# A change to a kernel

A Trainium2 kernel in raw Bass. Each change is traced through the code before it is run; then its result is given, and at the end why.

## The inputs

The reference program's inputs, by name, type and shape:

~~~text
x: float32 [8, 112, 256]
ctx_1024: float32 [8, 375, 256]
mask_Bx1xSxS2_ik1: int32 [8, 1, 112, 375]
L0_attn_Wa_w: float32 [256, 256]
L0_attn_Wa_b: float32 [256]
L0_attn_Wb_w: float32 [256, 256]
L0_attn_Wb_b: float32 [256]
L0_attn_Wo_w: float32 [256, 256]
L0_attn_Wo_b: float32 [256]
L0_attn_C_w: float32 [256, 256]
L0_attn_C_b: float32 [256]
L0_attn_ln_g: float32 [256]
L0_attn_ln_b: float32 [256]
L0_attn_f1_w: float32 [1024, 256]
L0_attn_f1_b: float32 [1024]
L0_attn_f2_w: float32 [256, 1024]
L0_attn_f2_b: float32 [256]
L0_attn_p_w: float32 [256, 256]
L0_attn_p_b: float32 [256]
L0_attn_head_weights: float32 [16]
L0_xattn_Wq: float32 [256, 256]
L0_xattn_bq: float32 [256]
L0_xattn_Wk: float32 [256, 256]
L0_xattn_bk: float32 [256]
L0_xattn_Wv: float32 [256, 256]
L0_xattn_bv: float32 [256]
L0_ffn_w_router: float32 [256, 8]
L0_ffn_w_gating: float32 [256, 8]
L0_ffn_w_gate: float32 [8, 256, 1024]
L0_ffn_w_up: float32 [8, 256, 1024]
L0_ffn_w_down: float32 [8, 1024, 256]
~~~

## The kernel

This version passes the check below. Parts that the changes do not touch are left out, as marked.

~~~python
import concourse.bass as bass
from concourse import mybir
from contextlib import ExitStack
F32 = mybir.dt.float32
F32R = mybir.dt.float32r
I32 = mybir.dt.int32
ALU = mybir.AluOpType
ACT = mybir.ActivationFunctionType
AX = mybir.AxisListType
B, S, D = 8, 112, 256
SK = 375
H, DH = 16, 16
P = 128
KB = D // P
T = B * S
HALF = T // 2
BH = B // 2
FF = 1024
NF = FF // P
E = 8
KT, NK = 125, 3
HH = H // KB
HG = 4
NG = H // HG
GP = HG * DH
MR = S + HH
VW = DH + 1
RING = 4
LEAD = RING - 1
LN_EPS = 1e-5
MASKED = -1e30
W_A, W_B, W_O, W_C, W_P, W_Q, W_K, W_V = range(8)
# ... lines 33 to 40 stand in the diff
        def sb(name, shape, dt=F32, to=ctx):
            return to.enter_context(nc.sbuf_tensor(name, shape, dt))
# ... lines 43 to 49 stand in the diff
        wsq = sb("wsq", [P, 8, KB, D])
        wrt = sb("wrt", [P, KB, 2 * E])
        stats = sb("stats", [S, 4, B, 6])
        mv = sb("mv", [S, 4, B, 2])
        var = sb("var", [S, 4, B])
# ... lines 55 to 60 stand in the diff
        qhi, qlo = qhl[:, 0, :, :], qhl[:, 1, :, :]
        ident = consts[:, 0:P]
        headmask = consts[:, P:P + HG]
        rowmask = consts[:, P + HG:P + HG + HH]
# ... lines 65 to 105 stand in the diff
        x3T = sb("x3T", [P, KB, T], to=three)
        x3hi = sb("x3hi", [P, KB, T], F32R, to=three)
        x3lo = sb("x3lo", [P, KB, T], F32R, to=three)
        lg = sb("lg", [S, B, 2, E], to=three)
# ... lines 110 to 121 left out
        in_x = [sem(f"in_x{n}") for n in range(2)]
        in_consts, in_rows, in_ab, in_oc, in_pq, in_kv, in_router = map(
            sem, ("in_consts", "in_rows", "in_ab", "in_oc", "in_pq", "in_kv", "in_router"))
        in_ff = [sem(f"in_ff{n}") for n in range(2)]
        in_ctx = [sem(f"in_ctx{n}") for n in range(2)]
        in_mask = [sem(f"in_mask{n}") for n in range(2)]
        in_w = [sem(f"in_w{n}") for n in range(2)]
        out_cw, in_cw, out_done = sem("out_cw"), sem("in_cw"), sem("out_done")
        var_ready, rstd_ready, norm_ready = sem("var_ready"), sem("rstd_ready"), sem("norm_ready")
        dve_step = sem("dve_step")
# ... lines 132 to 139 stand in the diff
            sem("p_done"), sem("x1_ready"), sem("q_done"), sem("q_float"), sem("q_ready"))
        kv_done, khi_ready, kv_out, mb_ready, mb_some = (
            sem("kv_done"), sem("khi_ready"), sem("kv_out"), sem("mb_ready"), sem("mb_some"))
        qboth_ready, qb_ready, s_done, max_ready = (
            sem("qboth_ready"), sem("qb_ready"), sem("s_done"), sem("max_ready"))
        maxT_done, maxT_out, weighed_ready = sem("maxT_done"), sem("maxT_out"), sem("weighed_ready")
        st_done, exp_done, pv_done, o_out, o_step = (
            sem("st_done"), sem("exp_done"), sem("pv_done"), sem("o_out"), sem("o_step"))
        att_consts = sem("att_consts")
        passed = sem("passed")
        x3_float, x3_split, lg_done, soft_exp, lg_ready, cw_ready, cwT_done, cwT_ready = map(
            sem, ("x3_float", "x3_split", "lg_done", "soft_exp", "lg_ready", "cw_ready", "cwT_done", "cwT_ready"))
        w_hi, w_lo, g_done, u_done, silu_ready, h_float, hhi_ready, h_split = map(
            sem, ("w_hi", "w_lo", "g_done", "u_done", "silu_ready", "h_float", "hhi_ready", "h_split"))
        chunk_used, y_out, acc_done, fin_done, fin_out = map(
            sem, ("chunk_used", "y_out", "acc_done", "fin_done", "fin_out"))
# ... lines 156 to 160 left out
        def at(eng, s, count):
            eng.wait_ge(s, count + started(s))
        def at_all(eng, *counts):
            for s, n in counts:
                at(eng, s, n)
                eng.sem_inc(passed, 1)
        def begin(eng, *sems):
            for s in sems:
                eng.sem_inc(s, started(s))
        def half(b):
            return slice(b * HALF, (b + 1) * HALF)
        def seq(b):
            return slice(b * S, (b + 1) * S)
        def pair(n):
            return bank[:, n:n + 2, 0:HALF]
# ... lines 176 to 186 left out
        def chunk(w, r, what):
            part = w[:, r, what * 2 * P:(what + 1) * 2 * P]
# ... lines 189 to 191 left out
        def _(sp):
            xv = x.rearrange("s (n b) d -> n s b d", n=2)
            sp.dma_start(xs[:, 0:BH, :], xv[0]).then_inc(in_x[0], 16)
            sp.dma_start(consts[:, :], constants).then_inc(in_consts, 16)
            sp.dma_start(cols[:, :], columns).then_inc(in_consts, 16)
            sp.dma_start(xs[:, BH:B, :], xv[1]).then_inc(in_x[1], 16)
            sp.dma_start(wsq[:, W_A:W_B + 1, :, :], square[:, W_A:W_B + 1, :, :]).then_inc(in_ab, 16)
            sp.dma_start(wsq[:, W_O:W_C + 1, :, :], square[:, W_O:W_C + 1, :, :]).then_inc(in_oc, 16)
            sp.dma_start(rowv[:, :, :], rows.rearrange("r d -> (r d)").partition_broadcast(KT)
# ... lines 201 to 209 stand in the diff
                sp.dma_start(raw_part(s, 0), gate_v[e, :, :, f]).then_inc(in_w[s], 16)
                sp.dma_start(raw_part(s, 1), up_v[e, :, :, f]).then_inc(in_w[s], 16)
                sp.dma_start(raw_part(s, 2), down_v[e, :, n, :]).then_inc(in_w[s], 16)
# ... lines 213 to 225 stand in the diff
                    load_batch(2 * i + 2 + s, s)
            with sp.Fori(1, E) as e:
                for s in range(2):
                    at_all(sp, (w_hi, 8 * (e - 1) + 4 * s + 4), (w_lo, 8 * (e - 1) + 4 * s + 4))
                    load_experts(e, s)
            ov = out.rearrange("b s d -> s b d")
            for n in range(4):
                sp.wait_ge(fin_out, n + 1)
                sp.dma_start(ov[:, 2 * n:2 * n + 2, :], xs[:, 2 * n:2 * n + 2, :]).then_inc(out_done, 16)
            sp.wait_ge(out_done, 64)
        @block.gpsimd
        def _(pool):
# ... lines 238 to 243 left out
            link(pool.memset(nhalf[:, :], -0.5))
            def rsqrt(ln, h):
                pool.wait_ge(var_ready, 2 * ln + h + 1)
                bs = slice(h * BH, (h + 1) * BH)
# ... lines 248 to 268 stand in the diff
                    at(pool, st_done, 6 * (b - 1) + 3 * (k + 1))
                for i in range(2):
                    heads = slice(i * HG, (i + 1) * HG)
                    v = smaxT[:, k, :].unsqueeze(1).to_broadcast([MR, HG, S])
# ... lines 273 to 278 stand in the diff
                at(pool, st_done, 6 * (b - 1) + 3)
                spread(b + 1, 1 - s, 0)
                weigh_rows(b, 1)
# ... lines 282 to 289 left out
            def split_low(e, n):
                at(pool, w_hi, 8 * e + n + 1)
                for what in range(3):
                    ins = pool.tensor_tensor(chunk(wlo, n % RING, what), raw_chunk(n // 4, n % 4, what),
                                             chunk(whi, n % RING, what).bitcast(F32), ALU.subtract)
                ins.then_inc(w_lo, 1)
            def accumulate(e):
                for m in range(KB):
                    at(pool, y_out, KB * e + m + 1)
                    at(pool, acc_done, KB * e + m)
                    pool.tensor_tensor(acc[:, m, :], acc[:, m, :], yw[:, m, :], ALU.add).then_inc(acc_done, 1)
# ... lines 301 to 322 left out
        def _(act):
            begin(act, exp_done, maxT_out, silu_ready)
            def turn_out(n, dst):
                act.wait_ge(turned, n + 1)
                act.activation(dst, pair(TB[n]), ACT.Copy).then_inc(turned_out, 1)
# ... lines 328 to 330 left out
            for h in range(2):
                for m in range(KB):
                    act.wait_ge(ab_done, 4 * h + m + 1)
                    act.activation(aT[:, m, half(h)], bank[:, 2 + m, 0:HALF], ACT.Tanh,
                                   bias=cols[:, C_A + m:C_A + m + 1]).then_inc(a_ready, 1)
            for n, hi in enumerate((w1hi, w2hi)):
# ... lines 337 to 353 stand in the diff
            def first_both(b):
                for rows in (slice(0, GP), slice(GP, P)):
                    for i in range(2):
                        own = slice(i * GP, (i + 1) * GP)
# ... lines 358 to 370 stand in the diff
                act.activation(smaxT[:, k, :], bank[0:MR, 7, 0:S], ACT.Copy)\
                   .then_inc(maxT_out, 1)
            def exps(b, u):
                k, t = u // NK, u % NK
                at(act, st_done, 6 * b + u + 1)
# ... lines 376 to 386 stand in the diff
                exps(b, 0)
                if more:
                    both(b + 1)
# ... lines 390 to 444 left out
        def _(dve):
            count = [0]
            def did(ins):
                count[0] += 1
                ins.then_inc(dve_step, 1)
            def sync():
                dve.wait_ge(dve_step, count[0])
            begin(dve, kv_out, max_ready, o_out, h_float, h_split, y_out)
            def statistics(ln, h, src):
                bs = range(h * BH, (h + 1) * BH)
                for b in bs:
                    did(dve.bn_stats(stats[:, ln, b, :], src[:, b, :]))
                sync()
                for b in bs:
                    did(dve.bn_aggr(mv[:, ln, b, :], stats[:, ln, b, :]))
                sync()
                dve.tensor_scalar(var[:, ln, bs.start:bs.stop], mv[:, ln, bs.start:bs.stop, 1], LN_EPS, None,
                                  ALU.add).then_inc(var_ready, 1)
            def normalize(ln, h, src, dst):
                dve.wait_ge(rstd_ready, 2 * ln + h + 1)
                for b in range(h * BH, (h + 1) * BH):
                    did(dve.tensor_scalar(dst[:, b, :], src[:, b, :], mv[:, ln, b, 0:1], rstd[:, ln, b:b + 1],
                                          ALU.subtract, ALU.mult))
                sync()
            for h in range(2):
                dve.wait_ge(in_x[h], 16)
                statistics(0, h, xs)
                normalize(0, h, xs, xn)
# ... lines 473 to 481 stand in the diff
                    dve.tensor_scalar(bT[:, m, half(h)], bank[:, 4 + m, 0:HALF], cols[:, C_B + m:C_B + m + 1], None,
                                      ALU.add).then_inc(b_ready, 1)
                for m in range(KB):
                    dve.wait_ge(a_ready, 2 * h + m + 1)
                    first = aT[:, m, half(h)].rearrange("p (b t) -> p b t", b=BH)[:, :, 0:1]
                    did(dve.memset(first, 0.0))
                    sync()
# ... lines 489 to 571 stand in the diff
                    at(dve, st_done, 6 * (b - 1))
                dve.tensor_scalar(mbias[0:S, s, 0:SK], mask_in[:, s, :], 0.0, MASKED, ALU.is_equal, ALU.mult)\
                   .then_inc(mb_ready, 1)
                dve.wait_ge(mb_ready, b + 1)
                dve.tensor_reduce(some[:, s, :], mbias[0:S, s, 0:SK].bitcast(F32), AX.X, ALU.max).then_inc(mb_some, 1)
# ... lines 577 to 587 left out
            def output(b, s):
                at(dve, pv_done, 2 * b + 2)
                o = bank[0:S, 6, 0:H * VW].rearrange("s (h v) -> s h v", h=H)
                dve.reciprocal(orec[:, :], o[:, :, DH]).then_inc(o_step, 1)
                dve.wait_ge(o_step, 3 * b + 1)
                dve.tensor_scalar(osum[:, :], orec[:, :], some[:, s, :], None, ALU.mult).then_inc(o_step, 1)
                dve.wait_ge(o_step, 3 * b + 2)
                dve.tensor_tensor(att[:, :, :], o[:, :, 0:DH], osum[:, :].unsqueeze(2).to_broadcast([S, H, DH]),
                                  ALU.mult).then_inc(o_step, 1)
# ... lines 597 to 610 stand in the diff
                for h in (8, 10, 12, 14):
                    row_max(b, s, h)
                if before:
# ... lines 614 to 632 left out
            for h in range(2):
                statistics(3, h, xs)
                normalize(3, h, xs, x3)
                dve.sem_inc(norm_ready, 1)
            for h in range(2):
                dve.wait_ge(turned_out, 6 + h + 1)
                did(dve.tensor_copy(x3hi[:, :, half(h)], x3T[:, :, half(h)]))
                sync()
                dve.tensor_tensor(x3lo[:, :, half(h)], x3T[:, :, half(h)], x3hi[:, :, half(h)].bitcast(F32),
                                  ALU.subtract).then_inc(x3_split, 1)
# ... lines 643 to 669 left out
            def hidden(e, n):
# ... lines 671 to 674 left out
                dve.tensor_tensor(hid[:, :].rearrange("p (h t) -> p h t", h=2), pair(2),
                                  sg[:, n % 2, :].rearrange("p (h t) -> p h t", h=2), ALU.mult).then_inc(h_float, 1)
# ... lines 677 to 680 left out
                dve.tensor_tensor(hlo[:, n % 2, :], hid[:, :], hhi[:, n % 2, :].bitcast(F32),
                                  ALU.subtract).then_inc(h_split, 1)
            def weigh(e, first=False):
                at(dve, chunk_used, 8 * e + 8)
                for m in range(KB):
                    if not first:
                        at(dve, acc_done, KB * (e - 1) + m + 1)
                    dve.tensor_tensor(yw[:, m, :].rearrange("p (h t) -> p h t", h=2), pair(4 + 2 * m),
                                      cwb[:, bass.ds(e, 1), :].rearrange("p o (h t) -> p (o h) t", h=2),
                                      ALU.mult).then_inc(y_out, 1)
# ... lines 691 to 698 left out
            for n in range(4):
                dve.wait_ge(fin_done, n + 1)
                dve.tensor_tensor(xs[:, 2 * n:2 * n + 2, :], bank[0:S, n, :].rearrange("s (b d) -> s b d", b=2),
                                  xs[:, 2 * n:2 * n + 2, :], ALU.add).then_inc(fin_out, 1)
        @block.tensor
        def _(pe):
            begin(pe, st_done, pv_done, maxT_done, chunk_used)
            mm = pe.matmul
            def turn(n, src, h):
                for k in range(KB):
                    for b in range(BH):
                        ins = pe.transpose(bank[:, TB[n] + k, b * S:(b + 1) * S],
                                           src[:, h * BH + b, k * P:(k + 1) * P], ident[0:S, 0:S])
                ins.then_inc(turned, 1)
# ... lines 713 to 720 stand in the diff
                pe.wait_ge(turned_out, h + 1)
                for j, w in enumerate((W_A, W_B)):
                    for m in range(KB):
                        if h:
                            pe.wait_ge((a_ready, b_ready)[j], m + 1)
                        for k in range(KB):
                            ins = mm(bank[:, 2 + 2 * j + m, 0:HALF], wsq[:, w, k, m * P:(m + 1) * P],
                                     nT[:, k, half(h)], start=k == 0, stop=k == KB - 1)
                        ins.then_inc(ab_done, 1)
# ... lines 730 to 735 stand in the diff
                        for k in range(KB):
                            ins = mm(o, src[:, k, seq(h * BH + b)], wsq[:, w, k, :],
# ... lines 738 to 746 stand in the diff
                    i = 0
                    for whi_, wlo_, mhi, mlo in ps:
                        for w, m in ((whi_, mhi), (whi_, mlo), (wlo_, mhi)):
# ... lines 750 to 819 stand in the diff
                at(pe, kv_out, 5 * b + 5 + (k == 1 and not last))
                pe.transpose(bank[0:MR, 7, 0:S], smax[:, k, :], ident[0:S, 0:S])\
                  .then_inc(maxT_done, 1)
            def scores_t(b, s, u, i):
                k, t = u // NK, u % NK
                if i == 0:
                    at(pe, exp_done, 6 * b + u - 1)
                    if t == 0:
                        at(pe, qb_ready, 8 * b + 4 * k + 4)
# ... lines 829 to 836 stand in the diff
                         weighed[:, k, i * HG:(i + 1) * HG, :].rearrange("p h t -> p (h t)"), start=False, stop=True)
                if i:
                    ins.then_inc(st_done, 1)
            def weighted(b, s, k, heads):
# ... lines 841 to 845 left out
                for j in heads:
                    h = k * HH + j
                    for t in range(NK):
                        ins = mm(bank[0:S, 6, h * VW:(h + 1) * VW], prob[:, k, t, j * S:(j + 1) * S],
# ... lines 850 to 864 stand in the diff
                    score(b, s, h + 1)
                def next_pair(h):
                    if more:
# ... lines 868 to 987 left out
def kernel(**inputs):
# ... lines 989 to 997 left out
    square = np.stack([in_blocks(w.T) for w in (
# ... lines 999 to 1028 left out
~~~

## The check

Each version is built for the chip and then run in the instruction-level simulator with its race detector on. The run must end, and the outputs must be finite and agree with the reference within bounds. A version can fail by a data race, a semaphore race, a deadlock, NaN or inf, wrong values, a read of memory that it has not written, or a refusal by the build. The simulator fills memory that was never written with NaN and refuses most reads of bytes that still belong to an earlier tile.

## Change 1, to the kernel above

~~~diff
--- before.py
+++ after.py
@@ -33,8 +33,12 @@
 C_A, C_B, C_Q, C_K, C_F1, C_F2 = 0, 2, 4, 6, 8, 16
 R_C, R_O, R_HEAD, R_G, R_B, R_P, R_V = range(7)
 GATE_SCALE = 10.0 / (1.0 + 1.4901161193847656e-08)
-TB = (0, 0, 2, 4, 4, 6, 0, 2)
-ZB = (6, 0)
+TB = (0, 6, 4, 2, 6, 4, 0, 2)
+ZB, FB, PB, QB = (0, 2), (4, 2), (4, 2), (4, 2)
+BESIDE = (2 * B * D + 4 * KB * T + BH * D + D + 6 * HALF + NF * D
+          - (KB * HH * S + KB * NK * HH * S + 2 * NG * HG * S + 2 * H + H * DH
+             + 2 * (SK + 1) + KB * MR + 2 * SK + KB * S))
+LAG = 2
 def decoder_layer(nc, x, context, mask, square, ff1, ff2, columns, rows, router, gate, up, down, constants, out):
     ctx = ExitStack()
     with ctx:
@@ -43,7 +47,6 @@
         def sem(name):
             return ctx.enter_context(nc.semaphore(name))
         xs = sb("xs", [S, B, D])
-        xpb = sb("xpb", [S, B, D])
         consts = sb("consts", [P, P + HG + HH])
         cols = sb("cols", [P, 18])
         rowv = sb("rowv", [KT, 7, D])
@@ -55,6 +58,11 @@
         rstd = sb("rstd", [S, 4, B])
         nhalf = sb("nhalf", [S, B])
         raw = sb("raw", [P, 2, 12 * D])
+        ffw = ctx.enter_context(ExitStack())
+        w1hi = sb("w1hi", [P, 2, KB * FF // 2], F32R, to=ffw)
+        w1lo = sb("w1lo", [P, 2, KB * FF // 2], F32R, to=ffw)
+        w2hi = sb("w2hi", [P, 2, NF // 2 * D], F32R, to=ffw)
+        ffw.close()
         whi = sb("whi", [P, RING, 6 * P], F32R)
         wlo = sb("wlo", [P, RING, 6 * P], F32R)
         qhl = sb("qhl", [P, 2, KB, T], F32R)
@@ -65,41 +73,43 @@
         cw_dram = nc.dram_tensor("cw_dram", (E, T), F32, kind="Internal").ap()
         bank = ctx.enter_context(nc.psum_tensor("bank", [P, 8, 512], F32))
         one = ctx.enter_context(ExitStack())
+        zt = sb("zt", [S, B, D], to=one)
         xn = sb("xn", [S, B, D], to=one)
-        zt = sb("zt", [S, B, D], to=one)
         nT = sb("nT", [P, KB, T], to=one)
         aT = sb("aT", [P, KB, T], to=one)
         bT = sb("bT", [P, KB, T], to=one)
         hT = sb("hT", [P, KB, T], to=one)
+        uT, qf = aT, bT
+        uhi, ulo = qhi, qlo
+        zb = sb("zb", [S, BH, D], to=one)
         bsum = sb("bsum", [S, D], to=one)
-        uT, qf = aT, bT
-        fT = sb("fT", [P, 2, T], to=one)
-        fhi = sb("fhi", [P, 2, T], F32R, to=one)
-        flo = sb("flo", [P, 2, T], F32R, to=one)
-        w1hi = sb("w1hi", [P, 2, KB * FF // 2], F32R, to=one)
-        w1lo = sb("w1lo", [P, 2, KB * FF // 2], F32R, to=one)
-        w2hi = sb("w2hi", [P, 2, NF // 2 * D], F32R, to=one)
+        fT = sb("fT", [P, 2, HALF], to=one)
+        fhi = sb("fhi", [P, 2, HALF], F32R, to=one)
+        flo = sb("flo", [P, 2, HALF], F32R, to=one)
         w2lo = sb("w2lo", [P, 2, NF // 2 * D], F32R, to=one)
-        uhi, ulo = qhi, qlo
         one.close()
         two = ctx.enter_context(ExitStack())
+        weighed = sb("weighed", [MR, KB, HH, S], F32R, to=two)
+        prob = sb("prob", [KT, KB, NK, HH * S], to=two)
+        qb = [[], []]
+        for part in ("high", "low"):
+            qb[1].append(sb(f"qb1_{part}", [P, NG, HG, S], F32R, to=two))
+        osum = sb("osum", [S, H], to=two)
+        orec = sb("orec", [S, H], to=two)
+        att = sb("att", [S, H, DH], to=two)
+        mbias = sb("mbias", [MR, 2, SK + 1], F32R, to=two)
+        smax = sb("smax", [S, KB, MR], to=two)
+        scored = sb("scored", [S, 2, SK], to=two)
+        smaxT = sb("smaxT", [MR, KB, S], to=two)
+        sb("beside", [P, BESIDE], to=two)
+        for part in ("high", "low"):
+            qb[0].append(sb(f"qb0_{part}", [P, NG, HG, S], F32R, to=two))
         cxt = sb("cxt", [P, 2, KB, SK], to=two)
         keys = sb("keys", [P, 2, NG, SK + 1], F32R, to=two)
         qboth = sb("qboth", [P, 2, NG, S], to=two)
-        qbh = sb("qbh", [P, 2, NG, HG, S], F32R, to=two)
-        qbl = sb("qbl", [P, 2, NG, HG, S], F32R, to=two)
         vs = sb("vs", [KT, 2, NK, H, VW], to=two)
         mask_in = sb("mask_in", [S, 2, SK], I32, to=two)
-        mbias = sb("mbias", [MR, 2, SK + 1], F32R, to=two)
         some = sb("some", [S, 2, 1], to=two)
-        smax = sb("smax", [S, KB, MR], to=two)
-        scored = sb("scored", [S, 2, SK], to=two)
-        smaxT = sb("smaxT", [MR, KB, S], to=two)
-        weighed = sb("weighed", [MR, KB, HH, S], F32R, to=two)
-        prob = sb("prob", [KT, KB, NK, HH * S], to=two)
-        osum = sb("osum", [S, H], to=two)
-        orec = sb("orec", [S, H], to=two)
-        att = sb("att", [S, H, DH], to=two)
         two.close()
         three = ctx.enter_context(ExitStack())
         x3 = sb("x3", [S, B, D], to=three)
@@ -132,8 +142,9 @@
         pool_step = sem("pool_step")
         turned, turned_out = sem("turned"), sem("turned_out")
         ab_done, a_ready, b_ready, h_ready = sem("ab_done"), sem("a_ready"), sem("b_ready"), sem("h_ready")
-        z_done, u_ready = sem("z_done"), sem("u_ready")
+        z_done, z_ready, zb_ready, u_ready = sem("z_done"), sem("z_ready"), sem("zb_ready"), sem("u_ready")
         ffw_hi, ffw_lo, u_split = sem("ffw_hi"), sem("ffw_lo"), sem("u_split")
+        fhi_ready = sem("fhi_ready")
         f1_done, gelu_ready, f_split, f2_done, v_ready = (
             sem("f1_done"), sem("gelu_ready"), sem("f_split"), sem("f2_done"), sem("v_ready"))
         p_done, x1_ready, q_done, q_float, q_ready = (
@@ -201,9 +212,7 @@
                          .rearrange("s (r d) -> s r d", r=7)).then_inc(in_rows, 16)
             sp.dma_start(raw[:, 0, 0:KB * FF], ff1.rearrange("p k f -> p (k f)")).then_inc(in_ff[0], 16)
             sp.dma_start(raw[:, 1, 0:NF * D], ff2.rearrange("p n d -> p (n d)")).then_inc(in_ff[1], 16)
-            sp.dma_start(wsq[:, W_P:W_Q + 1, :, :], square[:, W_P:W_Q + 1, :, :]).then_inc(in_pq, 16)
             sp.dma_start(wsq[:, W_K:W_V + 1, :, :], square[:, W_K:W_V + 1, :, :]).then_inc(in_kv, 16)
-            sp.dma_start(wrt[:, :, :], router).then_inc(in_router, 16)
             def load_experts(e, s):
                 f = slice(s * FF // 2, (s + 1) * FF // 2)
                 n = slice(s * NF // 2, (s + 1) * NF // 2)
@@ -213,13 +222,14 @@
             def load_batch(b, s):
                 sp.dma_start(cxt[:, s, :, :], context[b]).then_inc(in_ctx[s], 16)
                 sp.dma_start(mask_in[:, s, :], mask[b]).then_inc(in_mask[s], 16)
+            load_batch(0, 0)
+            sp.dma_start(wsq[:, W_P:W_Q + 1, :, :], square[:, W_P:W_Q + 1, :, :]).then_inc(in_pq, 16)
+            load_batch(1, 1)
+            sp.dma_start(wrt[:, :, :], router).then_inc(in_router, 16)
             sp.wait_ge(ffw_hi, 4)
             sp.wait_ge(ffw_lo, 4)
             load_experts(0, 0)
             load_experts(0, 1)
-            sp.wait_ge(q_ready, 2)
-            load_batch(0, 0)
-            load_batch(1, 1)
             with sp.Fori(0, 3) as i:
                 for s in range(2):
                     at_all(sp, (kv_done, 5 * (2 * i + s) + 5), (mb_ready, 2 * i + s + 1))
@@ -248,21 +258,41 @@
                 pool.tensor_tensor(rstd[:, ln, bs], var[:, ln, bs], nhalf[:, bs], ALU.pow).then_inc(rstd_ready, 1)
             rsqrt(0, 0)
             rsqrt(0, 1)
-            for n, (hi, lo) in enumerate(((w1hi, w1lo), (w2hi, w2lo))):
-                for c in range(2):
-                    pool.wait_ge(ffw_hi, 2 * n + c + 1)
-                    src = raw[:, n, c * FF:(c + 1) * FF]
-                    pool.tensor_tensor(lo[:, c, :], src, hi[:, c, :].bitcast(F32), ALU.subtract).then_inc(ffw_lo, 1)
-            for ln in (1, 2):
-                rsqrt(ln, 0)
-                rsqrt(ln, 1)
+            def weight_low(n, c):
+                hi, lo = ((w1hi, w1lo), (w2hi, w2lo))[n]
+                pool.wait_ge(ffw_hi, 2 * n + c + 1)
+                pool.tensor_tensor(lo[:, c, :], raw[:, n, c * FF:(c + 1) * FF], hi[:, c, :].bitcast(F32),
+                                   ALU.subtract).then_inc(ffw_lo, 1)
+            def add_ln_b(h):
+                pool.wait_ge(z_ready, h + 1)
+                if h:
+                    pool.wait_ge(u_ready, h)
+                pool.tensor_tensor(zb[:, :, :], zt[:, h * BH:(h + 1) * BH, :],
+                                   rowv[0:S, R_B, :].unsqueeze(1).to_broadcast([S, BH, D]), ALU.add)\
+                    .then_inc(zb_ready, 1)
+            def hidden_low(f):
+                pool.wait_ge(fhi_ready, f + 1)
+                pool.tensor_tensor(flo[:, f % 2, :], fT[:, f % 2, :], fhi[:, f % 2, :].bitcast(F32),
+                                   ALU.subtract).then_inc(f_split, 1)
+            weight_low(0, 0)
+            weight_low(0, 1)
+            weight_low(1, 0)
+            add_ln_b(0)
+            rsqrt(1, 0)
+            weight_low(1, 1)
+            add_ln_b(1)
+            rsqrt(1, 1)
+            for f in range(2 * NF):
+                hidden_low(f)
+                if f == NF + 4:
+                    rsqrt(2, 0)
             def spread(b, s, k):
                 pool.wait_ge(qboth_ready, b + 1)
-                for part, dst in enumerate((qbh, qbl)):
+                for part, dst in enumerate(qb[s]):
                     for g in (2 * k, 2 * k + 1):
                         q = qboth[:, part, g, :].unsqueeze(1).to_broadcast([P, HG, S])
                         m = headmask.unsqueeze(2).to_broadcast([P, HG, S])
-                        pool.tensor_tensor(dst[:, s, g, :, :], q, m, ALU.mult).then_inc(qb_ready, 1)
+                        pool.tensor_tensor(dst[:, g, :, :], q, m, ALU.mult).then_inc(qb_ready, 1)
             def weigh_rows(b, k, first=False):
                 at(pool, maxT_out, 2 * b + k + 1)
                 if not first:
@@ -273,6 +303,7 @@
                     m = rowmask[0:MR, heads].unsqueeze(2).to_broadcast([MR, HG, S])
                     pool.tensor_tensor(weighed[:, k, heads, :], v, m, ALU.mult).then_inc(weighed_ready, 1)
             spread(0, 0, 0)
+            rsqrt(2, 1)
             spread(0, 0, 1)
             weigh_rows(0, 0, True)
             def attend(b, s):
@@ -337,17 +368,34 @@
                 act.wait_ge(in_ff[n], 16)
                 for c in range(2):
                     act.activation(hi[:, c, :], raw[:, n, c * FF:(c + 1) * FF], ACT.Copy).then_inc(ffw_hi, 1)
+            def key_high(b, s, k, kbank=7):
+                act.wait_ge(kv_done, 5 * b + k + 1)
+                for i in range(2):
+                    own = slice(i * GP, (i + 1) * GP)
+                    ins = act.activation(keys[own, s, 2 * k + i, 0:SK], bank[own, kbank, 0:SK], ACT.Identity,
+                                         bias=cols[own, C_K + k:C_K + k + 1])
+                ins.then_inc(khi_ready, 1)
+            key_high(0, 0, 0)
             act.wait_ge(h_ready, 4)
             turn_out(2, uT[:, :, half(0)])
-            turn_out(3, uT[:, :, half(1)])
-            for n in range(NF):
-                act.wait_ge(f1_done, n + 1)
-                if n >= 2:
-                    act.wait_ge(f_split, 2 * (n - 1))
-                act.activation(fT[:, n % 2, :].rearrange("p (h t) -> p h t", h=2), pair(2 * (n % 2)), ACT.Gelu,
+            key_high(0, 0, 1, 6)
+            def hidden_high(f):
+                n = f % NF
+                act.wait_ge(f1_done, f + 1)
+                if f >= 2:
+                    act.wait_ge(f_split, f - 1)
+                act.activation(fT[:, f % 2, :], bank[:, f % 2, 0:HALF], ACT.Gelu,
                                bias=cols[:, C_F1 + n:C_F1 + n + 1]).then_inc(gelu_ready, 1)
-            turn_out(4, nT[:, :, half(0)])
-            turn_out(5, nT[:, :, half(1)])
+                act.wait_ge(gelu_ready, f + 1)
+                if f >= 2:
+                    act.wait_ge(f2_done, f - 1)
+                act.activation(fhi[:, f % 2, :], fT[:, f % 2, :], ACT.Copy).then_inc(fhi_ready, 1)
+            for f in range(2 * NF):
+                hidden_high(f)
+                if f == 5:
+                    turn_out(3, uT[:, :, half(1)])
+                if f == NF + 6:
+                    turn_out(4, nT[:, :, half(0)])
             def both(b):
                 act.wait_ge(qb_ready, 8 * b)
                 first_both(b)
@@ -358,13 +406,6 @@
                         ins = act.activation(qboth[rows, :, i:NG:2, :],
                                              qhl[own, :, :, bass.ds(b * S, S)].bitcast(F32), ACT.Copy)
                 ins.then_inc(qboth_ready, 1)
-            def key_high(b, s, k):
-                act.wait_ge(kv_done, 5 * b + k + 1)
-                for i in range(2):
-                    own = slice(i * GP, (i + 1) * GP)
-                    ins = act.activation(keys[own, s, 2 * k + i, 0:SK], bank[own, 7, 0:SK], ACT.Identity,
-                                         bias=cols[own, C_K + k:C_K + k + 1])
-                ins.then_inc(khi_ready, 1)
             def max_out(b, k):
                 at(act, maxT_done, 2 * b + k + 1)
                 at(act, weighed_ready, 2 * (2 * b + k) - 2)
@@ -376,11 +417,11 @@
                 at(act, pv_done, 2 * b + k - 1)
                 act.activation(prob[:, k, t, :].rearrange("p (g t) -> p g t", g=2),
                                bank[0:KT, 2 + 2 * (u % 2):4 + 2 * (u % 2), 0:HG * S], ACT.Exp).then_inc(exp_done, 1)
+            act.wait_ge(q_ready, 1)
+            first_both(0)
+            turn_out(5, nT[:, :, half(1)])
+            max_out(0, 0)
             act.wait_ge(q_ready, 2)
-            first_both(0)
-            key_high(0, 0, 0)
-            key_high(0, 0, 1)
-            max_out(0, 0)
             def attend(b, s, more):
                 if more:
                     key_high(b + 1, 1 - s, 0)
@@ -473,9 +514,11 @@
                 dve.sem_inc(norm_ready, 1)
             dve.wait_ge(in_rows, 16)
             did(dve.tensor_tensor(bsum[:, :], rowv[0:S, R_C, :], rowv[0:S, R_O, :], ALU.add))
-            did(dve.tensor_tensor(xpb[:, :, :], xs[:, :, :],
+            did(dve.tensor_tensor(xs[:, :, :], xs[:, :, :],
                                   rowv[0:S, R_P, :].unsqueeze(1).to_broadcast([S, B, D]), ALU.add))
             dve.wait_ge(in_consts, 32)
+            dve.memset(vs[:, :, :, :, DH:VW], 1.0).then_inc(att_consts, 1)
+            dve.memset(keys[:, :, :, SK:SK + 1].bitcast(F32), 0.0).then_inc(att_consts, 1)
             for h in range(2):
                 for m in range(KB):
                     dve.wait_ge(ab_done, 4 * h + 2 + m + 1)
@@ -489,83 +532,89 @@
                     dve.wait_ge(b_ready, 2 * h + m + 1)
                     dve.tensor_tensor_scan(hT[:, m, half(h)], aT[:, m, half(h)], bT[:, m, half(h)], 0.0,
                                            ALU.mult, ALU.add).then_inc(h_ready, 1)
-            for h in range(2):
-                bs = slice(h * BH, (h + 1) * BH)
-                def over(r):
-                    return rowv[0:S, r, :].unsqueeze(1).to_broadcast([S, BH, D])
-                for n in range(2):
-                    dve.wait_ge(z_done, 2 * h + n + 1)
-                    zb = slice(h * BH + 2 * n, h * BH + 2 * n + 2)
-                    did(dve.tensor_tensor(zt[:, zb, :], bank[0:S, ZB[h] + n, :].rearrange("s (b d) -> s b d", b=2),
-                                          bsum[:, :].unsqueeze(1).to_broadcast([S, 2, D]), ALU.add))
-                sync()
-                did(dve.tensor_tensor(zt[:, bs, :], zt[:, bs, :], over(R_HEAD), ALU.mult))
-                sync()
-                statistics(1, h, zt)
-                normalize(1, h, zt, xn)
-                did(dve.tensor_tensor(xn[:, bs, :], xn[:, bs, :], over(R_G), ALU.mult))
-                sync()
-                did(dve.tensor_tensor(xn[:, bs, :], xn[:, bs, :], over(R_B), ALU.add))
-                sync()
-                dve.tensor_tensor(xn[:, bs, :], xn[:, bs, :], zt[:, bs, :], ALU.add).then_inc(u_ready, 1)
-            for h in range(2):
-                dve.wait_ge(turned_out, 2 + h + 1)
-                did(dve.tensor_copy(uhi[:, :, half(h)], uT[:, :, half(h)]))
-                sync()
-                dve.tensor_tensor(ulo[:, :, half(h)], uT[:, :, half(h)], uhi[:, :, half(h)].bitcast(F32),
-                                  ALU.subtract).then_inc(u_split, 1)
-            for n in range(NF):
-                dve.wait_ge(gelu_ready, n + 1)
-                if n >= 2:
-                    dve.wait_ge(f2_done, n - 1)
-                dve.tensor_copy(fhi[:, n % 2, :], fT[:, n % 2, :]).then_inc(f_split, 1)
-                dve.wait_ge(f_split, 2 * n + 1)
-                dve.tensor_tensor(flo[:, n % 2, :], fT[:, n % 2, :], fhi[:, n % 2, :].bitcast(F32),
-                                  ALU.subtract).then_inc(f_split, 1)
-            dve.wait_ge(f2_done, NF)
-            for m in range(KB):
-                dve.scalar_tensor_tensor(hT[:, m, :].rearrange("p (h t) -> p h t", h=2), pair(4 + 2 * m),
-                                         cols[:, C_F2 + m:C_F2 + m + 1],
-                                         uT[:, m, :].rearrange("p (h t) -> p h t", h=2),
-                                         ALU.add, ALU.add).then_inc(v_ready, 1)
-            for h in range(2):
-                for n in range(2):
-                    dve.wait_ge(p_done, 2 * h + n + 1)
-                    xb = slice(h * BH + 2 * n, h * BH + 2 * n + 2)
-                    did(dve.tensor_tensor(xs[:, xb, :], bank[0:S, 2 * h + n, :].rearrange("s (b d) -> s b d", b=2),
-                                          xpb[:, xb, :], ALU.add))
-                sync()
-                statistics(2, h, xs)
-                normalize(2, h, xs, xn)
-                dve.sem_inc(norm_ready, 1)
-            for h in range(2):
-                for m in range(KB):
-                    dve.wait_ge(q_done, 2 * h + m + 1)
-                    dve.tensor_scalar(qf[:, m, half(h)], bank[:, 2 * h + m, 0:HALF], cols[:, C_Q + m:C_Q + m + 1],
-                                      float(DH) ** -0.5, ALU.add, ALU.mult).then_inc(q_float, 1)
-                dve.wait_ge(q_float, 2 * h + 2)
-                did(dve.tensor_copy(qhi[:, :, half(h)], qf[:, :, half(h)]))
-                sync()
-                dve.tensor_tensor(qlo[:, :, half(h)], qf[:, :, half(h)], qhi[:, :, half(h)].bitcast(F32),
-                                  ALU.subtract).then_inc(q_ready, 1)
-            dve.wait_ge(q_ready, 2)
-            dve.tensor_copy(smax[:, :, 0:S], ident[0:S, 0:S].unsqueeze(1).to_broadcast([S, KB, S]))\
-               .then_inc(att_consts, 1)
-            dve.memset(mbias[96:MR, :, :].bitcast(F32), -1.0).then_inc(att_consts, 1)
-            dve.memset(vs[:, :, :, :, DH:VW], 1.0).then_inc(att_consts, 1)
-            dve.memset(keys[:, :, :, SK:SK + 1].bitcast(F32), 0.0).then_inc(att_consts, 1)
-            def key_low(b, s, k):
+            def key_low(b, s, k, kbank=7):
                 dve.wait_ge(khi_ready, KB * b + k + 1)
                 for i in range(2):
                     own, other = slice(i * GP, (i + 1) * GP), slice((1 - i) * GP, (2 - i) * GP)
                     ins = dve.scalar_tensor_tensor(
-                        keys[other, s, 2 * k + i, 0:SK], bank[own, 7, 0:SK], cols[own, C_K + k:C_K + k + 1],
+                        keys[other, s, 2 * k + i, 0:SK], bank[own, kbank, 0:SK], cols[own, C_K + k:C_K + k + 1],
                         keys[own, s, 2 * k + i, 0:SK].bitcast(F32), ALU.add, ALU.subtract)
                 ins.then_inc(kv_out, 1)
             def values(b, s, t):
                 dve.wait_ge(kv_done, 5 * b + KB + t + 1)
                 dve.tensor_tensor(vs[:, s, t, :, 0:DH], bank[0:KT, 7, 0:D].rearrange("t (h d) -> t h d", h=H),
                                   rowv[:, R_V, :].rearrange("t (h d) -> t h d", h=H), ALU.add).then_inc(kv_out, 1)
+            def z_of(h):
+                for n in range(2):
+                    dve.wait_ge(z_done, 2 * h + n + 1)
+                    zs = slice(h * BH + 2 * n, h * BH + 2 * n + 2)
+                    did(dve.tensor_tensor(zt[:, zs, :], bank[0:S, ZB[h] + n, :].rearrange("s (b d) -> s b d", b=2),
+                                          bsum[:, :].unsqueeze(1).to_broadcast([S, 2, D]), ALU.add))
+                sync()
+                bs = slice(h * BH, (h + 1) * BH)
+                did(dve.tensor_tensor(zt[:, bs, :], zt[:, bs, :],
+                                      rowv[0:S, R_HEAD, :].unsqueeze(1).to_broadcast([S, BH, D]), ALU.mult))
+                sync()
+                dve.sem_inc(z_ready, 1)
+            def u_of(h):
+                statistics(1, h, zt)
+                for b in range(h * BH, (h + 1) * BH):
+                    did(dve.scalar_tensor_tensor(xn[:, b, :], zt[:, b, :], mv[:, 1, b, 0:1], rowv[0:S, R_G, :],
+                                                 ALU.subtract, ALU.mult))
+                sync()
+                dve.wait_ge(rstd_ready, 2 + h + 1)
+                dve.wait_ge(zb_ready, h + 1)
+                for b in range(h * BH, (h + 1) * BH):
+                    ins = dve.scalar_tensor_tensor(xn[:, b, :], xn[:, b, :], rstd[:, 1, b:b + 1],
+                                                   zb[:, b - h * BH, :], ALU.mult, ALU.add)
+                ins.then_inc(u_ready, 1)
+            def split_u(h):
+                dve.wait_ge(turned_out, 2 + h + 1)
+                did(dve.tensor_copy(uhi[:, :, half(h)], uT[:, :, half(h)]))
+                sync()
+                dve.tensor_tensor(ulo[:, :, half(h)], uT[:, :, half(h)], uhi[:, :, half(h)].bitcast(F32),
+                                  ALU.subtract).then_inc(u_split, 1)
+            def v_of(h):
+                dve.wait_ge(f2_done, NF * (h + 1))
+                for m in range(KB):
+                    dve.scalar_tensor_tensor(hT[:, m, half(h)], bank[:, FB[h] + m, 0:HALF],
+                                             cols[:, C_F2 + m:C_F2 + m + 1], uT[:, m, half(h)],
+                                             ALU.add, ALU.add).then_inc(v_ready, 1)
+            def x1_of(h):
+                for n in range(2):
+                    dve.wait_ge(p_done, 2 * h + n + 1)
+                    xb = slice(h * BH + 2 * n, h * BH + 2 * n + 2)
+                    did(dve.tensor_tensor(xs[:, xb, :], bank[0:S, PB[h] + n, :].rearrange("s (b d) -> s b d", b=2),
+                                          xs[:, xb, :], ALU.add))
+                sync()
+                statistics(2, h, xs)
+                normalize(2, h, xs, xn)
+                dve.sem_inc(norm_ready, 1)
+            def query(h, m):
+                dve.wait_ge(q_done, 2 * h + m + 1)
+                dve.tensor_scalar(qf[:, m, half(h)], bank[:, QB[h] + m, 0:HALF], cols[:, C_Q + m:C_Q + m + 1],
+                                  float(DH) ** -0.5, ALU.add, ALU.mult).then_inc(q_float, 1)
+            def split_q(h):
+                dve.wait_ge(q_float, 2 * h + 2)
+                did(dve.tensor_copy(qhi[:, :, half(h)], qf[:, :, half(h)]))
+                sync()
+                dve.tensor_tensor(qlo[:, :, half(h)], qf[:, :, half(h)], qhi[:, :, half(h)].bitcast(F32),
+                                  ALU.subtract).then_inc(q_ready, 1)
+            z_of(0)
+            u_of(0)
+            z_of(1)
+            split_u(0)
+            key_low(0, 0, 0)
+            key_low(0, 0, 1, 6)
+            u_of(1)
+            for t in range(NK):
+                values(0, 0, t)
+            split_u(1)
+            v_of(0)
+            x1_of(0)
+            query(0, 0)
+            query(0, 1)
+            split_q(0)
             def mask_bias(b, s, loads, first=False):
                 dve.wait_ge(in_mask[s], loads)
                 if not first:
@@ -597,14 +646,18 @@
                 dve.wait_ge(o_step, 3 * b + 3)
                 xb = xs[:, bass.ds(b, 1), :].rearrange("s o d -> s (o d)")
                 dve.tensor_tensor(xb, xb, att[:, :, :].rearrange("s h d -> s (h d)"), ALU.add).then_inc(o_out, 1)
-            key_low(0, 0, 0)
-            key_low(0, 0, 1)
-            for t in range(NK):
-                values(0, 0, t)
+            v_of(1)
+            dve.tensor_copy(smax[:, :, 0:S], ident[0:S, 0:S].unsqueeze(1).to_broadcast([S, KB, S]))\
+               .then_inc(att_consts, 1)
+            dve.memset(mbias[96:MR, :, :].bitcast(F32), -1.0).then_inc(att_consts, 1)
             dve.wait_ge(att_consts, 4)
             mask_bias(0, 0, 16, True)
-            for h in range(0, HH, 2):
+            x1_of(1)
+            for n, h in enumerate(range(0, HH, 2)):
                 row_max(0, 0, h)
+                if n in (1, 2):
+                    query(1, n - 1)
+            split_q(1)
             def attend(b, s, before, more, loads):
                 if more:
                     key_low(b + 1, 1 - s, 0)
@@ -713,8 +766,6 @@
             pe.wait_ge(in_consts, 32)
             for h in range(2):
                 pe.wait_ge(norm_ready, h + 1)
-                if h:
-                    pe.wait_ge(turned_out, 1)
                 turn(h, xn, h)
             pe.wait_ge(in_ab, 16)
             for h in range(2):
@@ -730,6 +781,7 @@
             pe.wait_ge(in_oc, 16)
             for h in range(2):
                 pe.wait_ge(h_ready, 2 * h + 2)
+                pe.wait_ge(turned_out, 2)
                 for b in range(BH):
                     o = bank[0:S, ZB[h] + b // 2, (b % 2) * D:(b % 2 + 1) * D]
                     for n, (src, w) in enumerate(((nT, W_O), (hT, W_C))):
@@ -738,9 +790,6 @@
                                      start=(n, k) == (0, 0), stop=(n, k) == (1, KB - 1))
                     if b % 2:
                         ins.then_inc(z_done, 1)
-            for h in range(2):
-                pe.wait_ge(u_ready, h + 1)
-                turn(2 + h, xn, h)
             def three_passes(outs, pairs):
                 for o, ps in zip(outs, pairs):
                     n = 3 * len(ps)
@@ -750,70 +799,91 @@
                             last = mm(o, w, m, start=i == 0, stop=i == n - 1)
                             i += 1
                 return last
-            def ff_down(n):
-                pe.wait_ge(f_split, 2 * n + 2)
+            def ff_up(f):
+                h, n = divmod(f, NF)
+                if f >= 2:
+                    pe.wait_ge(gelu_ready, f - 1)
+                w = slice(n * P, (n + 1) * P)
+                three_passes([bank[:, f % 2, 0:HALF]],
+                             [[(w1hi[:, k, w], w1lo[:, k, w], uhi[:, k, half(h)], ulo[:, k, half(h)])
+                               for k in range(KB)]]).then_inc(f1_done, 1)
+            def ff_down(f):
+                h, n = divmod(f, NF)
+                pe.wait_ge(f_split, f + 1)
                 for m in range(KB):
-                    for h in range(2):
-                        w = slice((n % 4) * D + m * P, (n % 4) * D + (m + 1) * P)
-                        for i, (wt, a) in enumerate(((w2hi, fhi), (w2hi, flo), (w2lo, fhi))):
-                            ins = mm(bank[:, 4 + 2 * m + h, 0:HALF], wt[:, n // 4, w], a[:, n % 2, half(h)],
-                                     start=n == 0 and i == 0, stop=n == NF - 1 and i == 2)
+                    w = slice((n % 4) * D + m * P, (n % 4) * D + (m + 1) * P)
+                    for i, (wt, a) in enumerate(((w2hi, fhi), (w2hi, flo), (w2lo, fhi))):
+                        ins = mm(bank[:, FB[h] + m, 0:HALF], wt[:, n // 4, w], a[:, f % 2, :],
+                                 start=n == 0 and i == 0, stop=n == NF - 1 and i == 2)
                 ins.then_inc(f2_done, 1)
-            pe.wait_ge(u_split, 2)
-            pe.wait_ge(ffw_lo, 4)
-            for n in range(NF):
-                if n >= 2:
-                    pe.wait_ge(gelu_ready, n - 1)
-                w = slice(n * P, (n + 1) * P)
-                ins = three_passes([bank[:, 2 * (n % 2) + h, 0:HALF] for h in range(2)],
-                                   [[(w1hi[:, k, w], w1lo[:, k, w], uhi[:, k, half(h)], ulo[:, k, half(h)])
-                                     for k in range(KB)] for h in range(2)])
-                ins.then_inc(f1_done, 1)
-                if n:
-                    ff_down(n - 1)
-            ff_down(NF - 1)
-            pe.wait_ge(in_pq, 16)
-            pe.wait_ge(v_ready, 2)
-            for h in range(2):
+            def p_of(h):
+                pe.wait_ge(v_ready, 2 * h + 2)
                 for b in range(BH):
-                    o = bank[0:S, 2 * h + b // 2, (b % 2) * D:(b % 2 + 1) * D]
+                    o = bank[0:S, PB[h] + b // 2, (b % 2) * D:(b % 2 + 1) * D]
                     for k in range(KB):
                         ins = mm(o, hT[:, k, seq(h * BH + b)], wsq[:, W_P, k, :], start=k == 0, stop=k == KB - 1)
                     if b % 2:
                         ins.then_inc(p_done, 1)
-            for h in range(2):
+            def turn_x1(h):
                 pe.wait_ge(norm_ready, 2 + h + 1)
                 turn(4 + h, xn, h)
-            for h in range(2):
+            def query(h, m):
                 pe.wait_ge(turned_out, 4 + h + 1)
-                for m in range(KB):
-                    for k in range(KB):
-                        ins = mm(bank[:, 2 * h + m, 0:HALF], wsq[:, W_Q, k, m * P:(m + 1) * P], nT[:, k, half(h)],
-                                 start=k == 0, stop=k == KB - 1)
-                    ins.then_inc(q_done, 1)
-            def key_value(b, s, g, loads=None, turned_before=True):
+                for k in range(KB):
+                    ins = mm(bank[:, QB[h] + m, 0:HALF], wsq[:, W_Q, k, m * P:(m + 1) * P], nT[:, k, half(h)],
+                             start=k == 0, stop=k == KB - 1)
+                ins.then_inc(q_done, 1)
+            def key_value(b, s, g, loads=None, turned_before=True, kbank=7):
                 if loads is not None:
                     pe.wait_ge(in_ctx[s], loads)
-                at(pe, kv_out, 5 * b + g)
+                at(pe, kv_out, 5 * b + (g if kbank == 7 else 0))
                 if g < KB and turned_before:
                     at(pe, maxT_out, 2 * b + g - 1)
                 for k in range(KB):
                     c = cxt[:, s, k, :]
                     if g < KB:
-                        ins = mm(bank[:, 7, 0:SK], wsq[:, W_K, k, g * P:(g + 1) * P], c,
+                        ins = mm(bank[:, kbank, 0:SK], wsq[:, W_K, k, g * P:(g + 1) * P], c,
                                  start=k == 0, stop=k == KB - 1)
                     else:
                         t = g - KB
                         ins = mm(bank[0:KT, 7, 0:D], c[:, t * KT:(t + 1) * KT], wsq[:, W_V, k, :],
                                  start=k == 0, stop=k == KB - 1)
                 ins.then_inc(kv_done, 1)
+            pe.wait_ge(in_kv, 16)
+            key_value(0, 0, 0, 16, False)
+            pe.wait_ge(u_ready, 1)
+            turn(2, xn, 0)
+            key_value(0, 0, 1, None, False, 6)
+            pe.wait_ge(u_split, 1)
+            pe.wait_ge(ffw_lo, 4)
+            for f in range(2 * NF + LAG):
+                if f == NF:
+                    pe.wait_ge(u_split, 2)
+                if f < 2 * NF:
+                    ff_up(f)
+                if f >= LAG:
+                    ff_down(f - LAG)
+                if f in (3, 4, 5):
+                    key_value(0, 0, f - 1, None, False)
+                if f == 5:
+                    pe.wait_ge(u_ready, 2)
+                    turn(3, xn, 1)
+                if f == NF + LAG:
+                    pe.wait_ge(in_pq, 16)
+                    p_of(0)
+                if f == NF + 6:
+                    turn_x1(0)
+                if f == 2 * NF:
+                    query(0, 0)
+                    query(0, 1)
+            p_of(1)
             def score(b, s, h):
                 if h % HH == 0:
                     at(pe, kv_out, 5 * b + 1 + h // HH)
                     at(pe, qb_ready, 8 * b + h // HH * 4 + 2)
                 at(pe, max_ready, H * b + h - 1)
                 g, j = h // HG, h % HG
-                mm(bank[0:S, h % 2, 0:SK + 1], qbh[:, s, g, j, :], keys[:, s, g, :], start=True, stop=True)\
+                mm(bank[0:S, h % 2, 0:SK + 1], qb[s][0][:, g, j, :], keys[:, s, g, :], start=True, stop=True)\
                     .then_inc(s_done, 1)
             def turn_max(b, k, last=False):
                 at(pe, max_ready, H * b + HH * (k + 1))
@@ -829,8 +899,8 @@
                 ks = slice(t * KT, (t + 1) * KT)
                 o = bank[0:KT, 2 + 2 * (u % 2) + i, 0:HG * S]
                 g = 2 * k + i
-                mm(o, keys[:, s, g, ks], qbh[:, s, g, :, :].rearrange("p h t -> p (h t)"), start=True, stop=False)
-                mm(o, keys[:, s, g, ks], qbl[:, s, g, :, :].rearrange("p h t -> p (h t)"), start=False, stop=False)
+                mm(o, keys[:, s, g, ks], qb[s][0][:, g, :, :].rearrange("p h t -> p (h t)"), start=True, stop=False)
+                mm(o, keys[:, s, g, ks], qb[s][1][:, g, :, :].rearrange("p h t -> p (h t)"), start=False, stop=False)
                 if t == 0:
                     at(pe, weighed_ready, 2 * (2 * b + k) + i + 1)
                 ins = mm(o, mbias[:, s, ks],
@@ -850,15 +920,17 @@
                                  vs[:, s, t, h, :], start=t == 0, stop=t == NK - 1)
                 if heads[-1] == HH - 1:
                     ins.then_inc(pv_done, 1)
-            pe.wait_ge(in_kv, 16)
-            pe.wait_ge(q_ready, 2)
-            for g in range(5):
-                key_value(0, 0, g, 16 if g == 0 else None, False)
             pe.wait_ge(att_consts, 4)
             pe.wait_ge(mb_ready, 1)
-            for h in range(HH):
+            for n, h in enumerate(range(0, HH, 2)):
                 score(0, 0, h)
+                score(0, 0, h + 1)
+                if n == 0:
+                    turn_x1(1)
+                if n in (1, 2):
+                    query(1, n - 1)
             turn_max(0, 0)
+            pe.wait_ge(q_ready, 2)
             def attend(b, s, before, more, loads):
                 def pair(h):
                     score(b, s, h)
~~~

### Trace

1. Diff in order.
 - Constants: `TB=(0,6,4,2,6,4,0,2)`, `ZB,FB,PB,QB`, `BESIDE`, `LAG=2`.
 - SBUF: `xpb` removed. `w1hi/w1lo/w2hi` share space with `whi/wlo`. Scope `one` is reordered with a new `zb` and half-width `fT/fhi/flo`. Scope `two` is reordered with `qb`, a filler `beside`, and `mbias`, `smax`, `scored` moved ahead of it.
 - Semaphores: `z_ready`, `zb_ready`, `fhi_ready`.
 - SP: loads of batches 0 and 1 move forward; the `q_ready` wait goes.
 - Pool: `weight_low`, `add_ln_b`, `hidden_low`; `rsqrt` moved.
 - ACT: `key_high(0,..)` early, `hidden_high` per half.
 - DVE: functions per half, attention constants in new places, `mbias` set before `x1_of(1)`.
 - PE: half-wise FF pipeline of 16+2 trips, early keys and values, `p_of`, `query`, and scores interleaved.

2. Space under `ffw`, in floats per partition: `w1hi` 2048, `w1lo` 2048, `w2hi` 2048, total 6144. `whi` is 4*768=3072, and `wlo` the same, total 6144. So `qhl` starts after them, and `uhi/ulo` do not overlay the weights in use. That pairing is exact.

3. Layout of `one`: zt 0–2048, xn –4096, nT –5888, aT –7680, bT –9472, hT 9472–11264, zb –12288, bsum –12544, fT –13440, fhi –14336, flo –15232, w2lo –17280.
 Layout of `two`, alignment padding left out: weighed 0–1792, prob –7168, qb1 high –8960, qb1 low –10752, osum –10768, orec –10784, att –11040, mbias 11040–11792, smax –12032, scored –12782, smaxT –13006. BESIDE = 17280−13006 = 4274, so `qb0`, `cxt`, `keys`, `qboth`, `vs`, `mask_in` start no lower than 17280, past all of `one`. The early loads and the early memsets of `vs` and `keys` therefore touch no live tensor of `one`.

4. What do the low parts of `two` overlay, and when are they first written?
 `prob` lies over xn, nT and part of aT; ACT writes it after `st_done`. PE issues those scores only after `pe.wait_ge(q_ready, 2)`, by which time xn and nT have been consumed.
 `scored` lies over zb, bsum and the start of fT. The first `row_max` follows `v_of(1)`, which waits `f2_done` 16; that implies `f_split` 16, so Pool's last read of fT is done. Closed by that wait.
 `smax` lies in zb. zb's last reader is DVE's own `u_of(1)`, and the later chain through `u_split` and `f2_done` puts it far behind.

5. PSUM, the FF phase. Does `turn(3)` in banks 2,3 meet `FB[1]=2`? `turn(3)` is issued at f=5. ACT runs `turn_out(3)` after `hidden_high(5)`. The first `ff_down` into bank 2 is f−LAG=8, at trip 10, waiting `f_split` 9, which needs `fhi_ready` 9, incremented by ACT after `turn_out(3)`. Ordered. `turn(2)` in banks 4,5 is read out before `u_split` 1, so it precedes `ff_down(0)`. `turn_x1(0)` uses banks 6,7 at trip 14. It waits `norm_ready` 3, and DVE does `values(0,0,t)` and both `key_low` calls before that. `turn(5)` in banks 4,5 waits `norm_ready` 4, after DVE has read `query(0)`.

6. Does the pipeline stop? Trip 10 runs `p_of(0)`, needing `v_ready` 2 from `f2_done` 8; `ff_down(7)` was issued at trip 9. Trip 14 waits `norm_ready` 3, which needs `rsqrt(2,0)` after `hidden_low(12)`; that needs `ff_up(12)`, issued at trip 12. `query(0,0)` at trip 16 needs `turned_out` 5 from ACT after `hidden_high(14)`, and `ff_up(14)` is issued. At the tail, DVE's first `row_max` needs two scores, which need `qb_ready` 2 from Pool after `hidden_low(15)` and ACT's `first_both(0)` at `q_ready` 1. `x1_of(1)` comes before the scores are needed, and its `rsqrt(2,1)` follows `spread(0,0,0)`, which needs only `qboth_ready` 1. No cycle appears.

7. mbias over hT: 11040–11264 is shared, 224 floats. Inside hT that is local 1568–1792, i.e. k=1, tokens 672–896, sequences 6 and 7. In `mbias` it is buffer 0, columns 0–223.
 Who still uses those bytes? `v_of(1)` writes `hT[:, m, half(1)]`, tokens 448–896, with `.then_inc(v_ready, 1)`. PE's `p_of(1)` does `pe.wait_ge(v_ready, 2 * h + 2)`, i.e. 4, then `mm(o, hT[:, k, seq(h * BH + b)], ...)`; b=2,3 with k=1 reads exactly tokens 672–896 on all 128 partitions.

8. What does DVE do next? After `v_of(1)` come the `smax` copy, then `dve.memset(mbias[96:MR, :, :].bitcast(F32), -1.0)`, then `dve.wait_ge(att_consts, 4)`, then `mask_bias(0, 0, 16, True)`, and only then `x1_of(1)`, whose `dve.wait_ge(p_done, 2 * h + n + 1)` would show that PE has read hT.
 Could another wait order them? `f2_done` 16 is incremented by `ff_down(15)`, before `p_of(1)`. `att_consts` is incremented by DVE alone. `in_mask[0]` is a DMA load that finished long before. None follows PE's reads. The removed text had `q_ready` 2 ahead of these memsets, and `mbias` stood elsewhere; that wait is gone from this place.

9. So PE's read of hT on partitions 96–119 and DVE's memset are released by the same `v_ready` 4 / `f2_done` point and then run on separate engines. The Trainium skill's overview says engines run in parallel and meet only through semaphores. The mask write on partitions 0–111 has the same gap. Partition ranges intersect (hT is 128 wide), and byte ranges intersect by 896 bytes. Would allocator padding hide it? Every tensor before `mbias` is a multiple of 64 bytes. Rounding `osum` and `orec` up to 128 bytes would shift it by 32 floats and still leave 192 shared.

10. Remaining: `qb1` over bT and hT is written by `spread(1, ...)` after ACT's `both(1)`, issued after ACT's `act.wait_ge(q_ready, 2)`; `p_done` and the reads of `qf` lie behind it. `weighed` over zt follows `maxT_out`, with zt long consumed. The in-place `xs` add comes after DVE's own normalisation, and no other reader of the old value is printed.

11. Weighing: the banks and waits of the pipeline hold, and no deadlock shows. The overlap of `mbias` with the last 224 columns of hT is unordered on every schedule, and the race detector should report it at the memset or at `p_of(1)`. Wrong x1 values for sequences 6 and 7 would be the consequence if it went unreported. The forecast is a data race.

Verdict before the run: it fails with a data race (chance of passing: 6 in 100).

### Result

The version failed with a data race.

~~~text
RaceCondition: Single-core race (core 0)
WRITE(mbias) without proper synchronization with prior op WRITE(hT) which is DVE instruction #116, but this WRITE is only synchronized with DVE instructions through #113.
Prior Instruction I-1277 : DVE TensorScalarPtr out=[dt.float32@hT_set+1344:[[1792, 128], [1, 448]]] in=[dt.float32@bank_set+1536:[[4096, 128], [1, 448]], dt.float32@cols_set+17:[[18, 128], [1, 1]], dt.float32@aT_set+1344:[[1792, 128], [1, 448]]] op0=AluOpType.add reverse0=False op1=AluOpType.add reverse1=False apply_transpose=False is_tensor_scalar_addr=False is_scalar_tensor_tensor=True is_tensor_tensor_scan=False negate_second_output=False  update:S[v_ready]++1
Current Instruction I-1279 : DVE Memset out=[dt.float32@mbias_set+72192:[[752, 24], [1, 752]]] mode=Const constant=3212836864  update:S[att_consts]++1
~~~

## Trying a fix

Steps 7 and 8 found it. The message names the earlier party, `v_of(1)`'s k=1 write (#116, `hT_set+1344`), against the `mbias` memset, synchronized only through #113. A `p_done` 4 wait before the memset covers that write, `p_of(1)`'s reads and `mask_bias` too.

~~~diff
--- before.py
+++ after.py
@@ -650,4 +650,5 @@
             dve.tensor_copy(smax[:, :, 0:S], ident[0:S, 0:S].unsqueeze(1).to_broadcast([S, KB, S]))\
                .then_inc(att_consts, 1)
+            dve.wait_ge(p_done, 4)
             dve.memset(mbias[96:MR, :, :].bitcast(F32), -1.0).then_inc(att_consts, 1)
             dve.wait_ge(att_consts, 4)
~~~

`p_of(1)` waits for `v_ready` 4 and its last matmul raises `p_done` to 4, so the new wait orders both `v_of(1)` writes and PE's reads before the memset. It cannot deadlock: `p_of(1)` precedes PE's `att_consts` wait and needs nothing later from DVE. The layout is unchanged. The remaining risk is a hidden race in another overlay or in a left-out line; the printed chains for `scored`, `smax`, `qb` and `prob` appear ordered. Chance of passing: 83 in 100.

The patched version passed the check.

The run confirms that one wait for `p_done` 4 closes the race; the patched version was not run on a chip. It cures the fault and keeps the new layout. It gives up starting the memset, `mask_bias` and the first add of `x1_of(1)` before `p_of(1)` ends. "The printed chains for `scored`" goes too far: `row_max` is defined in left-out lines.

## Why change 1 failed

The rule comes from the message: for the race detector, queue order on DVE does not count as synchronization, so a write over bytes that DVE itself wrote needs a completion wait or an explicit drain. In the earlier kernel `mbias` did not overlay `hT`, and `dve.wait_ge(q_ready, 2)` stood before this memset.

A chip could be harmed: `p_of(1)` reads the shared floats on PE, unordered with the memset, and the overview page of the Trainium skill calls unsynced concurrent access to the same memory a real hazard. For the reported write-after-write pair alone, the model on the VectorE page of the Trainium skill holds the memset until every earlier Vector instruction has finished, because its output starts in another quadrant (partition 96) than that of the smax copy before it (partition 0).

The trace in hindsight. The trace's forecast was right. Step 7 decided it: the 224 shared floats, tokens 672 to 896 and sequences 6 and 7 recount correctly. Step 8 then tested only PE's read; the reported pair is DVE's own write in `v_of(1)` against the memset, so "Steps 7 and 8 found it" holds for the overlap and the missing wait but not for that pair. The PE pair is also unordered in the code, but the message does not name it; the wait in the patched version orders both.

Step 9, "released by the same `v_ready` 4 / `f2_done` point", is false: the memset waits for no v_ready, and DVE's last wait before it is f2_done 16. Step 4, "over xn, nT and part of aT", leaves out zt's last 256 floats (1792 to 2048). Step 10, "`qb1` over bT and hT", leaves out aT's last 512 (7168 to 7680). Step 6 on `row_max` rests on left-out lines.

To carry over. When a new memory layout or a moved write lets one tensor overlay another, compare the byte and partition ranges. Check that a completion wait, direct or through a chain of semaphores, or an explicit drain orders a compute instruction's new write after every earlier compute or DMA access to the shared SBUF bytes, by another engine or by the same engine.
